# A change to a kernel

A Trainium2 kernel in raw Bass. Each change is traced through the code before it is run; then its result is given, and at the end why.

## The inputs

From the reference program:

~~~python
kernel_name = 'mk_gnn_ffn_d1_gnn_r32_45f451'
~~~

The reference program's inputs, by name, type and shape:

~~~text
x: float32 [3125, 256]
src: int32 [50000]
dst: int32 [50000]
edge_weight: float32 [50000]
L0_gnn_W1: float32 [256, 256]
L0_gnn_b1: float32 [256]
L0_gnn_W2: float32 [256, 256]
L0_gnn_b2: float32 [256]
L0_gnn_eps: float32 [1]
L0_gnn_offset: float32 [256]
L0_gnn_scale: float32 [256]
L0_ffn_Wr: float32 [256, 8]
L0_ffn_br: float32 [8]
L0_ffn_ln_g: float32 [8, 256]
L0_ffn_ln_b: float32 [8, 256]
L0_ffn_W1: float32 [8, 256, 1024]
L0_ffn_b1: float32 [8, 1024]
L0_ffn_W2: float32 [8, 1024, 256]
L0_ffn_b2: float32 [8, 256]
~~~

## The kernel

This version passes the check below. Parts that the changes do not touch are left out, as marked.

~~~python
from contextlib import ExitStack
import numpy as np
import concourse.bass as bass
from concourse import mybir
ALU = mybir.AluOpType
ACT = mybir.ActivationFunctionType
AX_X = mybir.AxisListType.X
F32 = mybir.dt.float32
F16 = mybir.dt.float16
BF16 = mybir.dt.bfloat16
I32 = mybir.dt.int32
U32 = mybir.dt.uint32
U8 = mybir.dt.uint8
P = 128
def moe_gnn_program(nc, x, src, dst, edge_weight, gW1, gb1, gW2, gb2, geps, goffset, gscale,
                    Wr, br, ln_g, ln_b, W1, b1, W2, b2, sum_d):
    N, D = x.shape
    E = src.shape[0]
    NE, _, H = W1.shape
    KC, HC = D // P, H // P
    NT = (N + P - 1) // P
# ... lines 22 to 34 left out
    assert max(SN) <= P and all(t % HB == 0 for t in T0)
# ... lines 36 to 43 left out
    BIG = float(1 << 20)
# ... lines 45 to 47 left out
    KTOP = 2
    LN_EPS, GNN_EPS = 1e-5, 1e-10
    RC = KTOP * NT
    FT = (N * KTOP + NE * (P - 1)) // P
# ... lines 52 to 55 left out
    assert WE == 2 * HC * D
    LATE = (4, 5, 6, 0, 1, 2, 7, 3)
    G = 5
    assert NT % G == 0
    xl_d = nc.dram_tensor("xl_d", (N, 2 * D), F16, kind="Internal").ap()
    xn_d = nc.dram_tensor("xn_d", (N + P, D), F32, kind="Internal").ap()
    biasrow_d = nc.dram_tensor("biasrow_d", (3, D), BF16, kind="Internal").ap()
    with ExitStack() as ctx:
# ... lines 64 to 67 left out
        bank = [ctx.enter_context(nc.psum_tensor(f"bank{i}", [P, 512], F32)) for i in range(8)]
        Wall = sb("Wall", [P, 2 * NE * WE], F16)
# ... lines 70 to 77 left out
        def weights(at, const, n):
            return Wbytes[:, bass.ds(at + 2 * const, 2 * n)].bitcast(F16)
# ... lines 80 to 84 left out
        x_parts = f32view(Wall, w2f + NT * D, NT * D).bitcast(F16).rearrange("p (t d) -> p t d", d=2 * D)
        ring = f32view(Wall, 2 * w2f - RING * D, RING * D).bitcast(F16)
# ... lines 87 to 90 left out
        at = w2f + (NT + 1) * D
# ... lines 92 to 96 left out
        assert at + D <= 2 * w2f - RING * D
        at = 0
        e_oh = []
        for k in range(2):
            e_oh.append(f32view(Wall, at, CMAX * NB // 2).bitcast(F16).rearrange("p (b t) -> p b t", b=NB))
# ... lines 102 to 104 left out
        for k in range(3):
            spread_d.append(f32view(Wall, at, RG * NB // 2).bitcast(F16)[0:N2, :].rearrange("p (b t) -> p b t", b=NB))
            at += RG * NB // 2
        blk_rep = f32view(Wall, at, RG * NB // 2).bitcast(F16).rearrange("p (b t) -> p b t", b=NB)
        own_rep = f32view(Wall, at + RG * NB // 2, RG * NB // 2).bitcast(F16)[0:N2, :].rearrange("p (b t) -> p b t", b=NB)
# ... lines 110 to 113 left out
        base_h = f32view(Wall, at, P // 2).bitcast(F16)[0:N2, :]
        at += P // 2
        unit_h = f32view(Wall, at, P // 2).bitcast(F16)[0:N2, :]
        own_h = f32view(Wall, at + P // 2, P // 2).bitcast(F16)[0:N2, 0:NB]
# ... lines 118 to 121 left out
        pay_h = [w.bitcast(F16).rearrange("p (c two) -> p c two", two=2) for w in pay]
        at += 2 * (EC + 1)
        lane_h, step_h = (f32view(Wall, at + k * (EC + 1) // 2, (EC + 1) // 2).bitcast(F16) for k in range(2))
        at += EC + 1
        assert EC % 2 == 1
        lo_hot, hi_hot = (f32view(Wall, at + k * SR * P // 2, SR * P // 2).bitcast(F16)
# ... lines 128 to 134 left out
        blk_h = f32view(Wall, at, (EC + 1) // 2).bitcast(F16)[:, 0:EC]
# ... lines 136 to 145 left out
        sel = f32view(Wall, at, P).bitcast(F16)[0:NB, :]
        at += P
        after = f32view(Wall, at, P).bitcast(F16)[0:NB, :]
# ... lines 149 to 154 left out
        assert at <= w2f
# ... lines 156 to 158 left out
        down_h, delta_h = (small25[:, k:k + 1].bitcast(F16)[:, 0:1] for k in range(14, 16))
# ... lines 160 to 164 left out
        assert at <= w2f
        rec_all = gbuf[:, :, :].rearrange("p a d -> p (a d)")
        rec_i = rec_all[:, 0:EC].bitcast(I32)
        at = EC + 1
        rec_key, rec_w = (rec_all[:, at + k * STEPS // 2:at + (k + 1) * STEPS // 2].bitcast(F16) for k in range(2))
        rec_lo = rec_all[:, at + STEPS:at + STEPS + STEPS // 2].bitcast(F16)
        at += STEPS + STEPS // 2
        above_big = rec_all[:, at:at + P // 2].bitcast(BF16)
        assert at + P // 2 <= 6 * D
# ... lines 174 to 177 left out
        Sw = RB[:, NT * D - SWF:NT * D].bitcast(F16).rearrange("p (s k h n c) -> p s k h n c", s=SWB, k=2, h=HB // 2, c=2)
        rep = RB[:, NT * D - SWF - TABF - REPF:NT * D - SWF - TABF].bitcast(F16).rearrange("p (n c) -> p n c", c=2)
        blk_tab, slot_tab = (RB[0:1, NT * D - SWF - lo:NT * D - SWF - hi].bitcast(I32) for lo, hi in ((STEPS, 0), (TABF, STEPS)))
        xs = [RA[:, q * D:(q + 1) * D] for q in range(XR)]
        at = XR * D
        xhi, xlo, hhi, hlo, h32, ysb = [], [], [], [], [], []
        for q in range(2):
            for lst, n in ((xhi, D // 2), (xlo, D // 2), (hhi, H // 2), (hlo, H // 2)):
                lst.append(RA[:, at:at + n].bitcast(F16))
# ... lines 187 to 191 left out
        assert at <= NT * D
# ... lines 193 to 196 left out
        aggT, h1T, xT = ([rec_all[:, (2 * k + q) * D:(2 * k + q + 1) * D] for q in range(2)] for k in range(3))
        xT = xT + aggT
# ... lines 199 to 203 left out
        iota_f = sb("iota_f", [P, P], F32)
        iota_h = sb("iota_h", [P, 256], F16)
        tile_at = sb("tile_at", [P, NT], F32)
        part_i = sb("part_i", [P, 1], F32)
        zero_h = sb("zero_h", [P, 256], F16)
        one_h = sb("one_h", [P, 1], F16)
        one_b = sb("one_b", [3, P], BF16)
        w_scale = sb("w_scale", [P, 1], F32)
        w_back = sb("w_back", [P, 1], F32)
        small = sb("small", [P, 4 * P], F32)
        exp_tab = sb("exp_tab", [1, FT // XR], I32)
        exp_row = sb("exp_row", [1, FT + XR + FT // XR], F32)
        biasT = sb("biasT", [P, P], F32)
        b1T = sb("b1T", [P, NE * HC], F32)
        gb2raw = sb("gb2raw", [P, KC], F32)
        gb2parts = sb("gb2parts", [P, 3, KC], BF16)
        b2_tab = stage[:, 0:NE * D]
        spare = sb("spare", [P, 1], F32)
        slot_tok = sb("slot_tok", [P, FT], I32)
        slot_gate = sb("slot_gate", [P, FT], F32)
        eps1 = sb("eps1", [P, 1], F32)
        Wr_sb = sb("Wr_sb", [P, KC, NE], F32)
        br_bc = sb("br_bc", [P, NE], F32)
        lnt = sb("lnt", [P, 4, NT], F32)
        rstd = sb("rstd", [P, NT], F32)
        nmr = sb("nmr", [P, NT], F32)
        mean1 = sb("mean1", [P, NT], F32)
        warm = sb("warm", [P, 1], F32)
        ends = sb("ends", [P, 1], F32)
        stats = small[:, 0:NT * 6].rearrange("p (t s) -> p t s", s=6)
        at = NT * 6
        cnt, cprev, first = (small[:, at + 32 * k:at + 32 * (k + 1)] for k in range(3))
        at += 96
        room_i, room_f = small[:, at:at + 33].bitcast(I32), small[:, at + 34:at + 67]
        at += 68
        past = small[0:32, at:at + P].bitcast(F16)
        assert at + P <= 4 * P
        last_tab = small[0:1, 0:EC].bitcast(I32)
        rows_in = stage[:, 0:P]
        e_key, e_idx = (stage[:, (k + 1) * 400:(k + 1) * 400 + EC].bitcast(I32) for k in range(2))
        ew = stage[:, 1200:1200 + EC]
# ... lines 245 to 260 stand in the diff
        pos_n = rslice(3, RC).bitcast(I32)
        SCH = RC // 5
        assert SCH % 2 == 0
        slot_lo = RB[:, 0:RC * P // 2].bitcast(BF16).rearrange("p (h n c) -> p h n c", n=P, c=2)
        at = RC * P // 2
        slot_hi = RB[:, at:at + RC * FT].bitcast(BF16).rearrange("p (h k n c) -> p h k n c", k=2, n=FT, c=2)
        assert at + RC * FT <= NT * D
        GTF = SCH * 3 * FT // 2
        gt_homes = [RB[:, at + GTF * c:at + GTF * (c + 1)] for c in range(3)]
        assert at + 3 * GTF <= NT * D
        gt_homes += [RA[:, 4 * P * 8 + GTF * c:4 * P * 8 + GTF * (c + 1)] for c in range(RC // SCH - 3)]
        slot_gt = [home.bitcast(BF16).rearrange("p (h k n c) -> p h k n c", k=3, n=FT, c=2) for home in gt_homes]
        rep_b = biasT[:, :].bitcast(BF16).rearrange("p (n c) -> p n c", c=2)
        lo_b, hi_b, tile_b, node_b, gate_1, gate_2, gate_3 = (
            rt[:, 1800 + 25 * k:1800 + 25 * k + RC // 2].bitcast(BF16) for k in range(7))
        gate_left = rt[:, 1975:1975 + RC]
        down_p = rt[:, 2040:2041]
        slot_none = rt[:, 450:450 + FT]
        edges_in = sem("edges_in")
        x_group = [sem(f"x_group{g}") for g in range(NT // G)]
        oh_built = sem("oh_built")
        col_counts = sem("col_counts")
        totals_ready = sem("totals_ready")
        block_starts = sem("block_starts")
        pairs_ready = sem("pairs_ready")
        pair_ends = sem("pair_ends")
        codes_ready = sem("codes_ready")
        code_row = sem("code_row")
        steps_ready = sem("steps_ready")
        spread_built = sem("spread_built")
        place_mm = sem("place_mm")
        place_taken = sem("place_taken")
        eps_in = sem("eps_in")
        w_peak = sem("w_peak")
        w_rows = sem("w_rows")
        w_tops = sem("w_tops")
        scale_ready = sem("scale_ready")
        scale_mm = sem("scale_mm")
        hi_rows = sem("hi_rows")
        xl_rows = sem("xl_rows")
        sums_done = sem("sums_done")
# ... lines 302 to 311 left out
        var_ready = sem("var_ready")
        root_done = sem("root_done")
# ... lines 314 to 318 left out
        dve_step = sem("dve_step")
# ... lines 320 to 358 left out
        h2_relu = sem("h2_relu")
# ... lines 360 to 366 left out
        lg_mm = sem("lg_mm")
# ... lines 368 to 405 left out
        def turned_in(t):
            if t < DEEP + 2:
                return t % 2, t - 2
            return t % 4, t - 4
# ... lines 410 to 417 left out
        def rank_ticks(c):
# ... lines 419 to 426 left out
            assert at["words"] <= whole - 3 and at["take"] - at["place"] <= 2 * every
# ... lines 428 to 434 left out
        assert max(CONV_AT) < CH[-1]
# ... lines 436 to 448 left out
        def _(sp):
# ... lines 450 to 467 left out
            sp.dma_start(Wr_sb[:, :, :], Wr.rearrange("(c p) e -> p c e", p=P)).then_inc(small_in, 16)
            sp.dma_start(br_bc[:, :], br.partition_broadcast(P)).then_inc(small_in, 16)
# ... lines 470 to 561 left out
        def _(pool):
            steps = [0]
            def link(ins):
                steps[0] += 1
                ins.then_inc(pool_step, 1)
                pool.wait_ge(pool_step, steps[0])
# ... lines 568 to 579 left out
            pool.tensor_copy(iota_f[:, :], iota_i[:, 0:P])
# ... lines 581 to 591 left out
            link(pool.tensor_scalar(down_n, part_i[0:NB, :], -1.0, float(NB), ALU.mult, ALU.add))
# ... lines 593 to 597 left out
            pool.tensor_scalar(tile_at[:, :], iota_i[:, 0:NT], float(P), None, ALU.mult)
            pool.tensor_scalar(spare[:, :], part_i[:, :], float(N + 1), None, ALU.add)
# ... lines 600 to 602 left out
            link(pool.memset(unit_h[32:N2, :], float(1 << LOW)))
# ... lines 604 to 613 left out
            link(pool.tensor_copy(own_rep, own_h.rearrange("p (b a) -> p b a", a=1).to_broadcast([N2, NB, RG])))
            link(pool.tensor_copy(blk_rep, iota_h[:, 0:NB].rearrange("p (b a) -> p b a", a=1).to_broadcast([P, NB, RG])))
# ... lines 616 to 680 left out
        def _(pe):
            mm = nc.tensor.matmul
# ... lines 683 to 686 left out
            misc = bank[7]
            ranks = bank[6]
            one_h32 = one_h[0:32, :]
            def column_counts(c, k):
                pe.wait_ge(oh_built, sum(groups(j) for j in range(c)) + k + 1)
                for t in group_cols(c, k):
                    m = mm(ranks[0:NB, t:t + 1], e_oh[c % 2][:, :, t], one_h[:, 0:1], start=True, stop=True)
                m.then_inc(col_counts, 1)
            def starts_of_blocks(c):
                pe.wait_ge(totals_ready, c + 1)
                mm(ranks[0:NB, 160:161], above[0:NB, 0:NB], incl[:, CH[c] - 1:CH[c]], start=True, stop=True).then_inc(block_starts, 1)
            def ends_of_pairs(c):
                pe.wait_ge(pairs_ready, c + 1)
                mm(ranks[0:NB, 164:165], upto[0:NB, 0:NB], pairs_n, start=True, stop=True).then_inc(pair_ends, 1)
            def row_of_codes(c):
                pe.wait_ge(codes_ready, c + 1)
                mm(ranks[0:1, 192:192 + SN[c]], down_h, sel[:, 0:SN[c]], start=True, stop=True)
                mm(ranks[0:1, 320:320 + SN[c]], delta_h, sel[:, 0:SN[c]], start=True, stop=True)
                mm(ranks[0:SN[c], 450:451], sel[:, 0:SN[c]], delta_h, start=True, stop=True).then_inc(code_row, 1)
            def places(c, k):
# ... lines 707 to 713 left out
                mm(o, above_big[:, :], e_oh[c % 2][:, :, cols[0]:cols[-1] + 1], start=True, stop=False)
                mm(o, unit_h, spread_d[n % 3][:, :, 0:len(cols)], start=False, stop=True).then_inc(place_mm, 1)
# ... lines 716 to 729 left out
            def sort_step(c, k):
# ... lines 731 to 736 left out
                mm(bank[0][:, 0:PAY * SN[c]], lo_hot[:, n // HB % 2, n % HB // 2, :, n % 2],
                   hi_word[:, s, 0:2 * SN[c]].bitcast(F16), start=k == 0, stop=k == CH[c] - 1).then_inc(sort_mm, 1)
            def turn_indices(c):
                pe.wait_ge(idx_out, c + 1)
                nc.tensor.transpose(misc[0:SN[c], 0:P], idx_s[:, 0:SN[c]], ident[:, :]).then_inc(idx_turned, 1)
            def indices_by_tile(c):
                pe.wait_ge(idx_back, c + 1)
                mm(misc[0:1, 256:256 + CH[c]], ones[0:SN[c], 0:1], tile_hot[c % 2][0:SN[c], 0:CH[c]], start=True, stop=True)
                mm(misc[:, P:P + CH[c]], idx_t[0:SN[c], :], tile_hot[c % 2][0:SN[c], 0:CH[c]], start=True, stop=True).then_inc(idx_mm, 1)
# ... lines 746 to 754 left out
            def agg_step(c, i):
# ... lines 756 to 766 left out
                mm(o, high, ring[:, bass.ds(at, D)], start=True, stop=False)
                mm(o, low, ring[:, bass.ds(at, D)], start=False, stop=False)
                mm(o, high, ring[:, bass.ds(at + D, D)], start=False, stop=True).then_inc(agg_mm, 1)
            def ln_b_product(j):
# ... lines 771 to 775 left out
                for hc in range(HC // 2):
                    for kc in range(KC):
                        w = kc * H + (HC // 2 * a + hc) * P
                        m = mm(misc[:, hc:hc + 1], stages[load % 2][:, w:w + P],
                               biasT[:, 80 + KC * e + kc:81 + KC * e + kc], start=kc == 0, stop=kc == KC - 1)
# ... lines 781 to 785 left out
            mm(misc[0:1, 0:P], w_max[:, 0:1], ident[:, :], start=True, stop=True).then_inc(w_rows, 1)
            ends_of_pairs(0)
            pe.wait_ge(w_tops, 1)
            mm(misc[:, 200:201], ones[0:1, :], w_top, start=True, stop=True).then_inc(scale_mm, 1)
# ... lines 790 to 795 left out
            nc.tensor.transpose(misc[:, 0:P], rows_in, ident[:, :]).then_inc(bias_mm, 1)
# ... lines 797 to 821 left out
            for n in range(-2, NT + 2 * G + 4):
                t = n + 2
                if 0 <= t < NT:
                    if t >= 2:
                        pe.wait_ge(t_out, t - 1)
                    pe.wait_ge(acc_sum, t + 1)
                    for kc in range(KC):
                        m = nc.tensor.transpose(bank[t % 2][:, kc * P:kc * P + P], acc[:, t, kc * P:kc * P + P], ident[:, :])
                    m.then_inc(t_mm, 1)
                t = n - 2 * G - 2
                if 0 <= t < NT:
                    normalised(pe, t)
                    k, last = turned_in(t)
                    if k >= 2 and last < DEEP:
                        pe.wait_ge(t_out, NT)
                    elif last >= 0:
                        pe.wait_ge(r_out, last + 1)
                    for kc in range(KC):
                        m = nc.tensor.transpose(bank[(5, 6, 0, 1)[k]][:, kc * P:kc * P + P], xn[:, t, kc * P:kc * P + P], ident[:, :])
                    m.then_inc(r_mm, 1)
                t = n + 1
                if 0 <= t < NT:
                    pe.wait_ge(t_out, t + 1)
                    if t >= 2:
                        pe.wait_ge(h1_out, KC * (t - 1))
                    for oc in range(KC):
                        for kc in range(KC):
                            m = mm(bank[2 + t % 2][:, oc * P:oc * P + P], gw1[:, kc, oc * P:oc * P + P],
                                   aggT[t % 2][:, kc * P:kc * P + P], start=kc == 0, stop=kc == KC - 1)
                    m.then_inc(h1_mm, 1)
                t = n
                if 0 <= t < NT:
                    pe.wait_ge(h1_out, KC * (t + 1))
                    if t >= 1:
                        pe.wait_ge(h2_relu, t)
                    mm(bank[4][:, 0:D], one_b[:, :], gb2_rows, start=True, stop=False)
                    for kc in range(KC):
                        m = mm(bank[4][:, 0:D], h1T[t % 2][:, kc * P:kc * P + P], gw2[:, kc, :],
                               start=False, stop=kc == KC - 1)
                    m.then_inc(h2_mm, 1)
                t = n - 2 * G - 4
                if 0 <= t < NT:
                    pe.wait_ge(r_out, t + 1)
                    for kc in range(KC):
                        m = mm(misc[:, t * NE:(t + 1) * NE], xT[turned_in(t)[0]][:, kc * P:kc * P + P], Wr_sb[:, kc, :],
                               start=kc == 0, stop=kc == KC - 1)
                    m.then_inc(lg_mm, 1)
            pe.wait_ge(counts_ready, 1)
            mm(misc[:, 0:NE], above[:, :], cnt[:, 0:NE], start=True, stop=True)
            mm(misc[:, 32:32 + NE], ones[:, :], cnt[:, 0:NE], start=True, stop=True)
            mm(misc[0:NE, 64:65], cnt[:, 0:NE], ones[:, 0:1], start=True, stop=True).then_inc(counts_mm, 1)
            pe.wait_ge(room_ready, 1)
            mm(misc[0:NE, 96:97], upto[0:NE, 0:NE], room_f[0:NE, 32:33], start=True, stop=True).then_inc(ends_mm, 1)
            pe.wait_ge(past_ready, 1)
            mm(misc[0:1, 128:128 + FT], one_h32[0:NE, :], past[0:NE, 0:FT], start=True, stop=True).then_inc(table_mm, 1)
            for c in range(RC):
                if c % SCH == 0:
                    pe.wait_ge(slot_hi_built, c // SCH + 1)
                m = mm(bank[0][:, 0:2 * FT], slot_lo[:, c // 2, :, c % 2],
                       slot_hi[:, c // 2, :, :, c % 2].rearrange("p k n -> p (k n)"), start=c == 0, stop=c == RC - 1)
            m.then_inc(slots_mm, 1)
            def turn(t, q, n):
                pe.wait_ge(xs_in[q], 16 * n)
                pe.wait_ge(fx_split, t + 1)
                for kc in range(KC):
                    m = nc.tensor.transpose(bank[6 + q % 2][:, kc * P:kc * P + P], xs[q][:, kc * P:kc * P + P], ident[:, :])
                m.then_inc(ft_mm, 1)
            def experts(group):
                word = pe.value_load(exp_tab[0:1, bass.ds(group, 1)], min_val=0, max_val=NE ** (XR + 2) - 1)
                return [(word // NE ** k) % NE for k in range(XR + 2)]
            def up_part(t, q, e, hc):
                if hc == 0:
                    pe.wait_ge(fx_split, 2 + t + 1)
                if hc % 4 == 0:
                    pe.wait_ge(gelu_done, 2 * t + hc // 4 + 1)
                o = bank[2 * q + hc // 4][:, (hc % 4) * P:(hc % 4) * P + P]
                for kc in range(KC):
                    w = [weights(e, (part * KC + kc) * H + hc * P, P) for part in range(2)]
                    xh, xo = xhi[q][:, kc * P:kc * P + P], xlo[q][:, kc * P:kc * P + P]
                    mm(o, w[0], xh, start=kc == 0, stop=False)
                    mm(o, w[0], xo, start=False, stop=False)
                    m = mm(o, w[1], xh, start=False, stop=kc == KC - 1)
                if hc % 4 == 3:
                    m.then_inc(up_mm, 1)
            def down_part(t, q, e, hc):
                if hc == 0:
                    pe.wait_ge(y_out, t + 1)
                    pe.wait_ge(h_split, 2 + t + 1)
                w = weights(e, W2BASE + hc * 2 * D, 2 * D)
                hh, hl = hhi[q][:, hc * P:hc * P + P], hlo[q][:, hc * P:hc * P + P]
                if hc == HC - 1:
                    mm(bank[4 + q][:, 0:D], hl, weights(e, W2BASE + hc * 2 * D, D), start=False, stop=False)
                m = mm(bank[4 + q][:, 0:2 * D], hh, w, start=hc == 0, stop=hc == HC - 1)
                if hc < HC - 1:
                    mm(bank[4 + q][:, 0:D], hl, weights(e, W2BASE + hc * 2 * D, D), start=False, stop=False)
# ... lines 917 to 932 left out
            assert HC == 8
# ... lines 934 to 937 left out
            for c in range(RC):
                if c % SCH == 0:
                    pe.wait_ge(slot_gate_built, c // SCH + 1)
                m = mm(bank[5][:, 0:3 * FT], slot_lo[:, c // 2, :, c % 2],
                       slot_gt[c // SCH][:, c % SCH // 2, :, :, c % 2].rearrange("p k n -> p (k n)"),
                       start=c == 0, stop=c == RC - 1)
# ... lines 944 to 963 left out
        def _(act):
            act.nop().then_inc(gelu_done, 4)
            def root(nth, lo, hi):
                act.wait_ge(var_ready, nth)
                act.activation(rstd[:, lo:hi], lnt[:, 2, lo:hi], ACT.Sqrt).then_inc(root_done, 1)
            passed = lambda t: x_parts[:, t, 0:D].bitcast(BF16)
            for t in range(NT):
                if t % G == 0:
                    act.wait_ge(x_group[t // G], 32 if t // G == NT // G - 1 else 16)
                last = act.activation(passed(t), x_in[:, t, :], ACT.Copy, accum_out=lnt[:, 3, t:t + 1])
            last.then_inc(sums_done, 1)
            act.wait_ge(sums_done, 1)
            act.activation(lnt[:, 0, :], lnt[:, 3, :], ACT.Copy, scale=-1.0 / D).then_inc(sums_done, 1)
            act.wait_ge(sums_done, 2)
            for t in range(NT):
                last = act.activation(passed(t), x_in[:, t, :], ACT.Square, bias=lnt[:, 0, t:t + 1], accum_out=lnt[:, 1, t:t + 1])
# ... lines 980 to 982 left out
            for t in range(NT):
                act.activation(x_parts[:, t, 0:D], x_in[:, t, :], ACT.Identity, scale=rstd[:, t:t + 1], bias=nmr[:, t:t + 1]
# ... lines 985 to 987 left out
            act.activation(eps1[:, :], eps1[:, :], ACT.Copy, bias=1.0).then_inc(act_step, 1)
# ... lines 989 to 1008 left out
            def w1_high(e, a, load):
                act.wait_ge(staged[load % 2], 16 * (load // 2 + 1))
                if e == NE - 1:
                    assert load % 2 == 0
# ... lines 1013 to 1029 left out
                    act.wait_ge(w_done, len(CONV) + j)
                w2_high(j // 2, j % 2)
            act.wait_ge(agg_added, STEPS)
            for n in range(-2, NT + 2 * G + 4):
                t = n + 2
                if 0 <= t < NT:
                    act.wait_ge(t_mm, t + 1)
                    if t >= 2:
                        act.wait_ge(h1_mm, t - 1)
                    act.activation(aggT[t % 2], bank[t % 2][:, 0:D], ACT.Copy, scale=w_back[:, 0:1]).then_inc(t_out, 1)
                t = n - 2 * G - 3
                if 0 <= t < NT:
                    act.wait_ge(r_mm, t + 1)
                    k, last = turned_in(t)
                    if k >= 2 and last < DEEP:
                        act.wait_ge(h1_mm, NT)
                    elif last >= 0:
                        act.wait_ge(lg_mm, last + 1)
                    act.activation(xT[k], bank[(5, 6, 0, 1)[k]][:, 0:D], ACT.Copy).then_inc(r_out, 1)
                t = n + 1
                if 0 <= t < NT:
                    act.wait_ge(h1_mm, t + 1)
                    if t >= 2:
                        act.wait_ge(h2_mm, t - 1)
                    for oc in range(KC):
                        act.activation(h1T[t % 2][:, oc * P:oc * P + P], bank[2 + t % 2][:, oc * P:oc * P + P], ACT.Relu,
                                       bias=biasT[:, 96 + oc:97 + oc]).then_inc(h1_out, 1)
                t = n
                if t > 0 and t % G == 0 and t <= NT + G:
                    g = t // G - 1
                    root(2 + g, G * max(g - 1, 0), min(G * (g + 1), NT))
                if 0 <= t < NT:
                    act.wait_ge(h2_mm, t + 1)
                    act.activation(h2[:, t, :], bank[4][:, 0:D], ACT.Relu).then_inc(h2_relu, 1)
                if n in LATE_AT:
                    late(LATE_AT[n])
                if n in (NT + 1, NT + G + 1):
                    g = n // G - 2
                    act.wait_ge(xn_coef, g + 1)
                    for v in range(G * g, G * (g + 1)):
                        if by_act(v):
                            act.activation(xn[:, v, :], x1[:, v, :], ACT.Identity, scale=rstd[:, v:v + 1], bias=nmr[:, v:v + 1]
                                           ).then_inc(norm_act, 1)
            act.wait_ge(var_ready, 3 + NT // G)
            act.activation(lnt[:, 1, :], lnt[:, 3, :], ACT.Sqrt).then_inc(root_done, 1)
            act.wait_ge(top_ready, 1)
            act.activation(gate[:, 1, :], r_e, ACT.Exp).then_inc(exp_done, 1)
            act.wait_ge(h2_mm, NT)
            act.wait_ge(x1_done, NT)
            for j in range(2):
                late(2 * len(LATE) - 2 + j)
            act.activation(warm[:, :], eps1[:, :], ACT.Gelu)
            def x_high(t, q):
                act.wait_ge(ft_mm, 2 + t + 1)
                act.wait_ge(up_mm, 2 * t + 2)
                act.activation(xhi[q], bank[6 + q][:, 0:D], ACT.Copy).then_inc(fx_hi, 1)
            def expert_word(group):
                return act.value_load(exp_tab[0:1, bass.ds(group, 1)], min_val=0, max_val=NE ** (XR + 2) - 1)
            def gelu(t, q, word, k):
                e = act.snap((word // NE ** k) % NE * HC)
                act.wait_ge(h_split, t + 1)
                for hb in range(2):
                    act.wait_ge(up_mm, 4 + 2 * t + hb + 1)
                    for hc in range(HC // 2 * hb, HC // 2 * (hb + 1)):
                        m = act.activation(h32[q][:, hc * P:hc * P + P], bank[2 * q + hb][:, (hc % 4) * P:(hc % 4) * P + P],
                                           ACT.Gelu, bias=b1T[:, bass.ds(e + hc, 1)], scale=1.0 / WSCALE)
                    m.then_inc(gelu_done, 1)
            def y_scale(t, q):
                act.wait_ge(y_out, 2 + t + 1)
                act.activation(ysb[q], ysb[q], ACT.Copy, scale=slot_gate[:, bass.ds(t, 1)]).then_inc(y_scaled, 1)
            x_high(0, 0)
            x_high(1, 1)
            word = expert_word(0)
            gelu(0, 0, word, 0)
            x_high(2, 0)
            gelu(1, 1, word, 1)
            with act.Fori(0, FT // XR - 1) as i:
                word = expert_word(i)
                for q in range(XR):
                    x_high(XR * i + q + 3, (q + 1) % 2)
                    gelu(XR * i + q + 2, q % 2, word, q + 2)
                    y_scale(XR * i + q, q % 2)
            word = expert_word(FT // XR - 1)
            for q in range(XR):
                t = FT - XR + q
                if t + 3 < FT:
                    x_high(t + 3, (t + 3) % 2)
                if t + 2 < FT:
# ... lines 1118 to 1120 left out
        def _(dve):
            steps = [0]
            def link(ins):
                steps[0] += 1
                ins.then_inc(dve_step, 1)
                dve.wait_ge(dve_step, steps[0])
# ... lines 1127 to 1135 left out
            def column_hots(c, k):
                cols = group_cols(c, k)
                n, c0 = len(cols), T0[c] + k * RG
                number = blk_rep[:, :, 0:n] if c else iota_h[:, 0:NB].rearrange("p (b a) -> p b a", a=1).to_broadcast([P, NB, n])
                dve.tensor_tensor(e_oh[c % 2][:, :, cols[0]:cols[-1] + 1], number,
                                  blk_h[:, c0:c0 + n].rearrange("p (a t) -> p a t", a=1).to_broadcast([P, NB, n]),
                                  ALU.is_equal).then_inc(oh_built, 1)
# ... lines 1143 to 1163 left out
            def codes(c):
# ... lines 1165 to 1170 left out
                link(dve.tensor_scalar(shift_n, delta_n, float(1 << SHIFT), None, ALU.mult))
# ... lines 1172 to 1177 left out
                link(dve.scalar_tensor_tensor(out=sel[:, 0:S], in0=iota_h[0:NB, 0:S], scalar=ends_n, in1=after[:, 0:S],
                                              op0=ALU.is_lt, op1=ALU.mult))
                dve.nop().then_inc(codes_ready, 1)
            def step_table(c):
# ... lines 1182 to 1184 left out
                link(dve.tensor_scalar(blk_tab[:, SB[c]:SB[c] + S], ranks[0:1, 192:192 + S], -float(D), float(NB * D), ALU.mult, ALU.add))
# ... lines 1186 to 1188 left out
                link(dve.tensor_scalar(row_i[:, 0:S], row_t[:, 0:S], float(C - 1), float(T0[c]), ALU.min, ALU.add))
# ... lines 1190 to 1192 left out
                for k in range(PACK - 2, -1, -1):
                    link(dve.scalar_tensor_tensor(out=slot_tab[:, h] if k == 0 else four[:, :, k], in0=four[:, :, k + 1],
                                                  scalar=float(RING), in1=four[:, :, k], op0=ALU.mult, op1=ALU.add))
                if c >= 2:
                    dve.wait_ge(idx_mm, c - 1)
                link(dve.tensor_scalar(tile_hot[c % 2][0:S, 0:C], iota_f[0:S, 0:C], tile_col[0:S, :], None, ALU.is_equal))
                dve.nop().then_inc(steps_ready, 1)
            def spread(c, k):
# ... lines 1201 to 1204 left out
                own = own_rep[:, :, 0:w] if c else own_h.rearrange("p (b a) -> p b a", a=1).to_broadcast([N2, NB, w])
                dve.tensor_tensor(spread_d[n % 3][:, :, 0:w], own,
                                  base_h[:, cols[0]:cols[-1] + 1].rearrange("p (a t) -> p a t", a=1).to_broadcast([N2, NB, w]),
                                  ALU.mult).then_inc(spread_built, 1)
            def take_places(c, k):
# ... lines 1210 to 1212 left out
                dve.tensor_reduce(pos_f[:, cols[0]:cols[-1] + 1], bank[4 + n % 2][:, 0:w * NB].rearrange("p (b t) -> p t b", b=NB),
                                  AX_X, ALU.max).then_inc(place_taken, 1)
            def lanes(c):
# ... lines 1216 to 1219 left out
                link(dve.tensor_scalar(lane_h[:, c0:c0 + C], pos_j[:, 0:C], float(P), None, ALU.add))
                link(dve.tensor_scalar(pos_j[:, 0:C], pos_i[:, 0:C], 7, P - 1, ALU.arith_shift_right, ALU.bitwise_and))
                link(dve.tensor_scalar(pos_i[:, 0:C], pos_i[:, 0:C], SHIFT, None, ALU.arith_shift_right))
                link(dve.scalar_tensor_tensor(out=step_h[:, c0:c0 + C], in0=pos_j[:, 0:C], scalar=float(P), in1=pos_i[:, 0:C],
# ... lines 1224 to 1245 left out
            def moments(lo, hi):
                m0, v0, m1, v1 = (stats[:, lo:hi, k] for k in (1, 2, 4, 5))
                mean, dev, var = (lnt[:, k, lo:hi] for k in range(3))
# ... lines 1249 to 1258 left out
            def coefficients(nth, lo, hi):
                dve.wait_ge(root_done, nth)
                refine(rstd[:, lo:hi], lnt[:, 2, lo:hi], lnt[:, 1, lo:hi])
                link(dve.scalar_tensor_tensor(out=nmr[:, lo:hi], in0=lnt[:, 0, lo:hi], scalar=-0.5, in1=rstd[:, lo:hi],
# ... lines 1263 to 1265 left out
            def node_and_index(at):
                link(dve.tensor_scalar(blk_i[:, at], e_key[:, at], P - 1, None, ALU.bitwise_and))
                dve.tensor_scalar(pay_h[0][:, at, 1], blk_i[:, at], float(P), None, ALU.add)
                link(dve.tensor_scalar(off_zero[:, at], e_idx[:, at], float(KOFF), float(P), ALU.is_ge, ALU.mult))
                dve.scalar_tensor_tensor(out=pay_h[1][:, at, 1], in0=e_idx[:, at], scalar=-float(KOFF), in1=off_zero[:, at],
# ... lines 1271 to 1276 left out
            dve.tensor_reduce(w_max[:, 0:1], ew, AX_X, ALU.max)
            link(dve.tensor_reduce(w_max[:, 1:2], ew, AX_X, ALU.min))
# ... lines 1279 to 1283 left out
            link(dve.tensor_reduce(w_top, bank[7][0:1, 0:P], AX_X, ALU.max))
# ... lines 1285 to 1301 left out
            def variances():
                dve.wait_ge(squares_done, 1)
                link(dve.tensor_scalar(lnt[:, 2, :], lnt[:, 1, :], 1.0 / D, LN_EPS, ALU.mult, ALU.add))
                dve.nop().then_inc(var_ready, 1)
            def scale_and_shift():
                dve.wait_ge(root_done, 1)
                refine(rstd[:, :], lnt[:, 2, :], lnt[:, 1, :])
                link(dve.tensor_scalar(rstd[:, :], rstd[:, :], XSCALE, None, ALU.mult))
                link(dve.tensor_tensor(nmr[:, :], lnt[:, 0, :], rstd[:, :], ALU.mult))
# ... lines 1311 to 1320 left out
            def sort_batch(j, w):
# ... lines 1322 to 1324 left out
                number = lambda rows: rep[:, 0:rows, :].rearrange("p (a n) c -> p a n c", a=1).to_broadcast([P, h, rows, 2])
                along = lambda a, rows: (a[:, n:n + 2 * h].rearrange("p (h a c) -> p h a c", a=1, c=2)
                                         .to_broadcast([P, h, rows, 2]))
                if j >= 2:
                    dve.wait_ge(sort_mm, n - HB)
                dve.tensor_tensor(hi_hot[:, s, 0:h, 0:SN[c], :], number(SN[c]), along(step_h, SN[c]), ALU.is_equal
                                  ).then_inc(steps_built, 1)
                dve.tensor_tensor(lo_hot[:, s, 0:h, :, :], number(P), along(lane_h, P), ALU.is_equal).then_inc(lanes_built, 1)
# ... lines 1333 to 1349 left out
            def indices(c):
                C, c0 = CH[c], T0[c]
                dve.wait_ge(idx_mm, c + 1)
                link(dve.tensor_scalar(step_f[:, 0:C], bank[7][:, P:P + C], 0.0, -float(P), ALU.is_gt, ALU.mult))
                link(dve.scalar_tensor_tensor(out=rec_i[:, c0:c0 + C], in0=bank[7][:, P:P + C], scalar=float(KOFF), in1=step_f[:, 0:C],
                                              op0=ALU.add, op1=ALU.add))
                dve.nop().then_inc(recs_taken, 1)
                link(dve.tensor_tensor_scan(row_t[:, 0:C], ones[0:1, 0:C], bank[7][0:1, 256:256 + C], float(SB[c]), ALU.mult, ALU.add))
# ... lines 1358 to 1381 left out
            def sw_batch(j):
                n, s = j * HB, j % SWB
                number = rep.rearrange("p (a n) c -> p a n c", a=1).to_broadcast([P, HB // 2, P, 2])
                along = lambda a: (a[:, n:n + HB].rearrange("p (h a c) -> p h a c", a=1, c=2)
                                   .to_broadcast([P, HB // 2, P, 2]))
# ... lines 1387 to 1389 left out
                link(dve.tensor_tensor(low, number, along(rec_key), ALU.is_equal))
# ... lines 1391 to 1467 left out
            for n in range(NT + G + 1):
# ... lines 1469 to 1480 left out
                if n < NT:
                    dve.wait_ge(h2_relu, n + 1)
# ... lines 1483 to 1494 left out
                if n % G == G - 1:
# ... lines 1496 to 1498 left out
                    if g < NT // G:
                        w = slice(G * g, G * (g + 1))
                        link(dve.tensor_scalar(mean1[:, w], lnt[:, 0, w], 0.5, None, ALU.mult))
                        link(dve.tensor_scalar(lnt[:, 2, w], lnt[:, 2, w], GNN_EPS, None, ALU.add))
                    if g:
                        w = slice(G * (g - 1), G * g)
                        v_, u_ = lnt[:, 2, w], lnt[:, 3, w]
                        link(dve.tensor_scalar(u_, v_, LN_EPS, None, ALU.add))
                        link(dve.scalar_tensor_tensor(out=v_, in0=u_, scalar=LN_EPS, in1=v_, op0=ALU.mult, op1=ALU.add))
                        link(dve.reciprocal(u_, u_))
                        link(dve.tensor_tensor(u_, u_, v_, ALU.mult))
                    dve.nop().then_inc(var_ready, 1)
            dve.nop().then_inc(var_ready, 1)
            dve.wait_ge(h1_out, KC * NT)
            link(dve.tensor_copy(rep_b, iota_h[:, 0:P].rearrange("p (n a) -> p n a", a=1).to_broadcast([P, P, 2])))
            dve.wait_ge(root_done, 3 + NT // G)
            refine(lnt[:, 1, :], lnt[:, 3, :], lnt[:, 2, :])
            link(dve.tensor_tensor(lnt[:, 1, :], lnt[:, 1, :], lnt[:, 3, :], ALU.mult))
            def place(nth, B, T, oh, cum, work, S, pos, table, misc=bank[7]):
                flat = oh.rearrange("p b t -> p (b t)")
                cflat = cum.rearrange("p b t -> p (b t)")
                link(dve.tensor_tensor_scan(cflat, one_h[:, 0:1].to_broadcast([P, B * T]), flat, 0.0, ALU.mult, ALU.add))
                link(dve.tensor_copy(cprev[:, 1:B], cum[:, 0:B - 1, T - 1]))
                link(dve.memset(cprev[:, 0:1], 0.0))
                link(dve.tensor_tensor(cnt[:, 0:B], cum[:, :, T - 1], cprev[:, 0:B], ALU.subtract))
                dve.nop().then_inc(counts_ready, 1)
                dve.wait_ge(counts_mm, nth)
                link(dve.tensor_scalar(room_i[:, 0:B], misc[:, 32:32 + B], float(P - 1), None, ALU.add))
                link(dve.tensor_scalar(room_i[0:B, 32:33], misc[0:B, 64:65], float(P - 1), None, ALU.add))
                link(dve.tensor_scalar(room_i[:, 0:B], room_i[:, 0:B], -P, None, ALU.bitwise_and))
                link(dve.tensor_scalar(room_i[0:B, 32:33], room_i[0:B, 32:33], -P, None, ALU.bitwise_and))
                link(dve.tensor_copy(room_f[:, 0:B], room_i[:, 0:B]))
                link(dve.tensor_copy(room_f[0:B, 32:33], room_i[0:B, 32:33]))
                link(dve.tensor_tensor_scan(first[:, 0:B], ones[:, 0:B], room_f[:, 0:B], 0.0, ALU.mult, ALU.add))
                link(dve.tensor_tensor(first[:, 0:B], first[:, 0:B], room_f[:, 0:B], ALU.subtract))
                link(dve.tensor_tensor(first[:, 0:B], first[:, 0:B], misc[:, 0:B], ALU.add))
                dve.nop().then_inc(room_ready, 1)
                link(dve.scalar_tensor_tensor(out=first[:, 0:B], in0=first[:, 0:B], scalar=-1.0, in1=cprev[:, 0:B],
                                              op0=ALU.add, op1=ALU.subtract))
                for b in range(B):
                    m = dve.scalar_tensor_tensor(out=work[:, b, :], in0=cum[:, b, :], scalar=first[:, b:b + 1], in1=oh[:, b, :],
                                                 op0=ALU.add, op1=ALU.mult)
                link(m)
                link(dve.tensor_reduce(pos, work.rearrange("p b t -> p t b"), AX_X, ALU.add))
                dve.wait_ge(ends_mm, nth)
                link(dve.tensor_scalar(ends[0:B, :], misc[0:B, 96:97], 1.0 / P, None, ALU.mult))
                link(dve.tensor_scalar(past[0:B, 0:S], iota_h[0:B, 0:S], ends[0:B, 0:1], None, ALU.is_ge))
                dve.nop().then_inc(past_ready, 1)
# ... lines 1547 to 1568 stand in the diff
                  FT, r_posf, exp_row[:, 0:FT])
            link(dve.tensor_copy(pos_n, r_posf))
            link(dve.tensor_scalar(pos_n, pos_n, P - 1, None, ALU.bitwise_and))
            link(dve.tensor_copy(pos_lo, pos_n))
            dve.tensor_scalar(down_p, part_i[:, :], 1.0, None, ALU.add)
            link(dve.tensor_tensor(pos_hi, r_posf, pos_lo, ALU.subtract))
            dve.tensor_copy(lo_b, pos_lo)
            link(dve.tensor_scalar(hi_b, pos_hi, 1.0 / P, None, ALU.mult))
            dve.wait_ge(exp_done, 1)
            link(dve.tensor_scalar(gate[:, 0, :], gate[:, 1, :], 1.0, None, ALU.add))
            link(dve.reciprocal(gate[:, 0, :], gate[:, 0, :]))
            link(dve.tensor_tensor(gate[:, 1, :], gate[:, 1, :], gate[:, 0, :], ALU.mult))
            link(dve.memset(exp_row[:, FT:FT + XR], 0.0))
            digit = [exp_row[:, k:k + FT].rearrange("p (g k) -> p g k", k=XR)[:, :, 0] for k in range(XR + 2)]
            words = exp_row[:, FT + XR:]
            for k in range(XR + 1, 0, -1):
                link(dve.scalar_tensor_tensor(out=exp_tab[:, :] if k == 1 else words, in0=digit[XR + 1] if k == XR + 1 else words,
                                              scalar=float(NE), in1=digit[k - 1], op0=ALU.mult, op1=ALU.add))
            for k in range(KTOP):
                dve.tensor_scalar(node_b[:, k * NT:(k + 1) * NT], r_ok, down_p, None, ALU.mult)
                dve.tensor_tensor(tile_b[:, k * NT:(k + 1) * NT], tile_at[:, 0:NT], r_ok, ALU.mult)
                link(dve.tensor_tensor(gate[:, k, :], gate[:, k, :], r_ok, ALU.mult))
            dve.wait_ge(rows_stored, STORES)
            HC2 = SCH // 2
            number = lambda rows: rep_b[:, 0:rows, :].rearrange("p (a n) c -> p a n c", a=1).to_broadcast([P, HC2, rows, 2])
            def per(a, c, rows):
                col = a[:, c * SCH:(c + 1) * SCH]
                return col.rearrange("p (h a c) -> p h a c", a=1, c=2).to_broadcast([P, HC2, rows, 2])
            for c in range(RC // SCH):
                h = slice(c * HC2, (c + 1) * HC2)
                link(dve.tensor_tensor(slot_hi[:, h, 1, :, :], number(FT), per(hi_b, c, FT), ALU.is_equal))
                dve.tensor_tensor(slot_hi[:, h, 0, :, :], slot_hi[:, h, 1, :, :], per(tile_b, c, FT), ALU.mult)
                dve.tensor_tensor(slot_lo[:, h, :, :], number(P), per(lo_b, c, P), ALU.is_equal)
                dve.tensor_tensor(slot_hi[:, h, 1, :, :], slot_hi[:, h, 1, :, :], per(node_b, c, FT), ALU.mult
                                  ).then_inc(slot_hi_built, 1)
            flat = gate.rearrange("p k t -> p (k t)")
            link(dve.tensor_copy(gate_1, flat))
            link(dve.tensor_tensor(gate_left, flat, gate_1, ALU.subtract))
            link(dve.tensor_copy(gate_2, gate_left))
            link(dve.tensor_tensor(gate_3, gate_left, gate_2, ALU.subtract))
# ... lines 1609 to 1611 left out
            link(dve.tensor_scalar(slot_none[:, 0:FT], slot_gate[:, :], 0.5, spare[:, 0:1], ALU.is_lt, ALU.mult))
# ... lines 1613 to 1617 left out
            def gate_hots(c):
                gt = slot_gt[c]
                link(dve.tensor_tensor(gt[:, :, 0, :, :], number(FT), per(hi_b, c, FT), ALU.is_equal))
# ... lines 1621 to 1655 left out
            for c in range(2, RC // SCH):
# ... lines 1657 to 1691 left out
~~~

## The check

Each version is built for the chip and then run in the instruction-level simulator with its race detector on. The run must end, and the outputs must be finite and agree with the reference within bounds. A version can fail by a data race, a semaphore race, a deadlock, NaN or inf, wrong values, a read of memory that it has not written, or a refusal by the build. The simulator fills memory that was never written with NaN and refuses most reads of bytes that still belong to an earlier tile.

## Change 1, to the kernel above

~~~diff
--- before.py
+++ after.py
@@ -245,16 +245,14 @@
         rt = gbuf[:, :, :].rearrange("p a d -> p (a d)")
         def rslice(k, n):
             return rt[:, 200 * k:200 * k + n]
-        lg = rslice(0, NT * NE).rearrange("p (t e) -> p t e", e=NE)
-        eq = rslice(1, NT * NE).rearrange("p (t e) -> p t e", e=NE)
-        cand = rslice(2, NT * NE).rearrange("p (t e) -> p t e", e=NE)
-        topv = rslice(3, 2 * NT).rearrange("p (k t) -> p k t", k=2)
-        topi = rslice(4, 2 * NT).rearrange("p (k t) -> p k t", k=2)
-        r_ok = rslice(5, NT)
+        assert 6 * D == 1536
+        lg, eq, cand = (rt[:, at:at + NT * NE].rearrange("p (t e) -> p t e", e=NE) for at in (512, 712, 1800))
+        topv, topi = (rt[:, at:at + 2 * NT].rearrange("p (k t) -> p k t", k=2) for at in (912, 962))
+        r_oh = rt[:, 1536:1536 + NE * RC // 2].bitcast(F16)
+        r_ok = rt[:, 1740:1740 + NT]
         r_e = rslice(6, NT)
-        gate = rt[:, 900:900 + 2 * NT].rearrange("p (k t) -> p k t", k=2)
-        r_oh = rt[:, 1400:1400 + NE * RC // 2].bitcast(F16)
-        r_cum = rt[:, 1600:1600 + NE * RC // 2].bitcast(F16)
+        gate = rt[:, 1250:1250 + 2 * NT].rearrange("p (k t) -> p k t", k=2)
+        r_cum = rt[:, 1300:1300 + NE * RC // 2].bitcast(F16)
         r_pos = rt[:, 0:NE * RC]
         r_posf = rslice(2, RC)
         pos_hi, pos_lo = (rt[:, 450 + 50 * k:450 + 50 * k + RC] for k in range(2))
@@ -1547,22 +1545,29 @@
                 dve.wait_ge(table_mm, nth)
                 link(dve.tensor_scalar(table, misc[0:1, 128:128 + S], float(B - 1), None, ALU.min))
                 return table
-            dve.wait_ge(lg_mm, NT)
-            bc_e = lambda a: a.rearrange("p (t a) -> p t a", a=1).to_broadcast([P, NT, NE])
-            e_row = iota_f[:, 0:NE].rearrange("p (a e) -> p a e", a=1).to_broadcast([P, NT, NE])
             oh = r_oh.rearrange("p (b t) -> p b t", b=NE)
-            link(dve.tensor_tensor(lg, bank[7][:, 0:NT * NE].rearrange("p (t e) -> p t e", e=NE), bc_e(lnt[:, 1, :]), ALU.mult))
-            link(dve.tensor_tensor(lg, lg, br_bc[:, :].rearrange("p (a e) -> p a e", a=1).to_broadcast([P, NT, NE]), ALU.add))
             link(dve.tensor_scalar(r_ok, tile_at[:, 0:NT], part_i[:, 0:1], float(N), ALU.add, ALU.is_lt))
-            for k in range(KTOP):
-                link(dve.tensor_reduce(topv[:, k, :], lg, AX_X, ALU.max))
-                link(dve.tensor_tensor(eq, lg, bc_e(topv[:, k, :]), ALU.is_lt))
-                link(dve.scalar_tensor_tensor(out=cand, in0=eq, scalar=float(NE), in1=e_row, op0=ALU.mult, op1=ALU.add))
-                link(dve.tensor_reduce(topi[:, k, :], cand, AX_X, ALU.min))
-                link(dve.tensor_tensor(eq, e_row, bc_e(topi[:, k, :]), ALU.is_equal))
-                if k == 0:
-                    link(dve.scalar_tensor_tensor(out=lg, in0=eq, scalar=-3.0e38, in1=lg, op0=ALU.mult, op1=ALU.add))
-                link(dve.tensor_tensor(oh[:, :, k * NT:(k + 1) * NT].rearrange("p b t -> p t b"), eq, bc_e(r_ok), ALU.mult))
+            def choose(lo, hi):
+                w = hi - lo
+                bc_e = lambda a: a[:, lo:hi].rearrange("p (t a) -> p t a", a=1).to_broadcast([P, w, NE])
+                e_row = iota_f[:, 0:NE].rearrange("p (a e) -> p a e", a=1).to_broadcast([P, w, NE])
+                bias = br_bc[:, :].rearrange("p (a e) -> p a e", a=1).to_broadcast([P, w, NE])
+                lg_, eq_, cand_ = (a[:, lo:hi, :] for a in (lg, eq, cand))
+                dve.wait_ge(lg_mm, hi)
+                link(dve.tensor_tensor(lg_, bank[7][:, lo * NE:hi * NE].rearrange("p (t e) -> p t e", e=NE),
+                                       bc_e(lnt[:, 1, :]), ALU.mult))
+                link(dve.tensor_tensor(lg_, lg_, bias, ALU.add))
+                for k in range(KTOP):
+                    link(dve.tensor_reduce(topv[:, k, lo:hi], lg_, AX_X, ALU.max))
+                    link(dve.tensor_tensor(eq_, lg_, bc_e(topv[:, k, :]), ALU.is_lt))
+                    link(dve.scalar_tensor_tensor(out=cand_, in0=eq_, scalar=float(NE), in1=e_row, op0=ALU.mult, op1=ALU.add))
+                    link(dve.tensor_reduce(topi[:, k, lo:hi], cand_, AX_X, ALU.min))
+                    link(dve.tensor_tensor(eq_, e_row, bc_e(topi[:, k, :]), ALU.is_equal))
+                    if k == 0:
+                        link(dve.scalar_tensor_tensor(out=lg_, in0=eq_, scalar=-3.0e38, in1=lg_, op0=ALU.mult, op1=ALU.add))
+                    link(dve.tensor_tensor(oh[:, :, k * NT + lo:k * NT + hi].rearrange("p b t -> p t b"), eq_, bc_e(r_ok), ALU.mult))
+            choose(0, NT - G)
+            choose(NT - G, NT)
             link(dve.tensor_tensor(r_e, topv[:, 1, :], topv[:, 0, :], ALU.subtract))
             dve.nop().then_inc(top_ready, 1)
             place(1, NE, RC, oh, r_cum.rearrange("p (b t) -> p b t", b=NE), r_pos.rearrange("p (b t) -> p b t", b=NE),
~~~

### Trace

1. The diff, in order.
 - Scratch views in `rt` (flat `gbuf`) move: `lg`, `eq`, `cand` to 512, 712, 1800; `topv`, `topi` to 912, 962; `r_oh` to 1536; `r_ok` to 1740; `gate` to 1250; `r_cum` to 1300. `assert 6 * D == 1536` is new.
 - The single `dve.wait_ge(lg_mm, NT)` goes. `r_ok` is now computed before any `lg_mm` wait.
 - `choose(lo, hi)` waits `lg_mm >= hi`, reads `bank[7][:, lo*NE:hi*NE]` and fills `oh`. It is called for (0, NT-G) and (NT-G, NT).

2. Sizes. The assert gives D = 256 and so KC = 2. The old strides of 200 for `NT*NE`, and node views spaced 25 apart holding `RC//2` words, fit NT = 25, NE = 8, RC = 50, G = 5; these numbers are used below. The calls are then `choose(0, 20)` and `choose(20, 25)`, reading bank 7 columns 0..159 and 160..199.

3. Do the new views overlap each other? `lg` is 512..711, `eq` 712..911, `topv` 912..961, `topi` 962..1011, `r_oh` 1536..1735 (8*50/2 = 200 words), `r_ok` 1740..1764, `cand` 1800..1999. `r_e` is 1200..1224, `gate` 1250..1299, `r_cum` 1300..1499. All are disjoint. `r_pos` 0..399, `r_posf` 400..449, `pos_hi` 450..499 and `pos_lo` 500..549 come after selection; the last meets only the dead `lg`. `lo_b` and its fellows from 1800 meet only the dead `cand`. This closes.

4. Do the early writes hit operands of matmuls still running? `aggT` is 0..511, `h1T` 512..1023, `xT[0:2]` 1024..1535, and `xT = xT + aggT` reuses 0..511. The logit matmuls still to run read only 0..511 and 1024..1535. `choose(0, 20)` writes 512..1011, 1536..1735 and 1800..1999, and `r_ok` is at 1740. None touches a live `xT`. The `h1T` space is free: DVE has passed `dve.wait_ge(h2_relu, n + 1)` up to 25, and ACT issues that relu after `act.wait_ge(h2_mm, t + 1)`. This closes.

5. `r_e` at 1200 lies inside `xT[0]`. It is written after `choose(20, 25)`, whose `dve.wait_ge(lg_mm, hi)` is 25, so every logit matmul has completed. `gate`, `r_cum` and `r_pos` follow. ACT's Exp writes `gate[:, 1, :]` only after `top_ready`, which follows the linked `r_e`. This closes.

6. Operands and indices. `bc_e(topv[:, k, :])` slices lo:hi from a 25-wide row, giving w = 20 or 5 broadcast to [P, w, 8]. `oh[:, :, k*25+lo : k*25+hi]` covers 0..19 and 20..24 for k = 0, then 25..44 and 45..49 for k = 1; together all 50 columns are written before `place` scans them. Each DVE instruction has at most one PSUM input. `r_ok` reads `tile_at` and `part_i`, pool constants from the start of the kernel. The links keep every read after its write. Values match the old loop tile by tile, since every reduction is along e. No fault here.

7. Semaphores. `lg_mm` is incremented by PE alone, one per tile, in order. Waits at 20 and 25 are reached without help from DVE beyond what the old wait needed, so no new cycle is visible.

8. Which PE work can remain when `choose(0, 20)` reads bank 7? PE issues `mm(misc[:, t * NE:(t + 1) * NE], xT[turned_in(t)[0]]...` with `misc = bank[7]`. For t = 24 it writes columns 192..199. At `lg_mm = 20`, tiles 20..24 may remain: columns 160..199, all 128 partitions. The columns differ from 0..159, but the bank and all four quadrants are the same. The Trainium skill's PSUM page states that a TensorE write against a VectorE access in one bank and quadrant collides even at disjoint columns, and that the hardware does not arbitrate.

9. Does another wait order those writes before the DVE read? DVE first passes `dve.wait_ge(root_done, 3 + NT // G)` = 8. That last increment is ACT's Sqrt after its loop. In the loop ACT executed `act.wait_ge(lg_mm, last + 1)` for `xT` reuse. At t = 24, `turned_in` gives last = 20 (for t past `DEEP + 2`), so the wait is `lg_mm >= 21`. Hence tiles 0..20 are ordered before the read.

10. Tiles 21..24: PE starts each after `pe.wait_ge(r_out, t + 1)`, and ACT's `r_out` for t = 24 precedes the Sqrt. That orders the start condition of the matmul, not its completion, before `root_done`. No other printed DVE wait names `lg_mm`; `h1_out`, `h2_relu` and `root_done` all come from ACT. So up to four tiles' matmuls into bank 7 are unordered with the DVE read of columns 0..159. The old wait at 25 was the line that closed this.

11. How close in time? After the last `r_out` PE has two short matmuls, while ACT runs a Sqrt and DVE runs `refine`, a multiply and `r_ok` first. An actual overlap is therefore narrow on the usual schedule. A detector that reasons from semaphores would still see the pair as unordered; one that compares only bytes, or only times, would see nothing.

12. Weighing. Aliasing, values, shapes and semaphores close. What stays open is one pair: PE writing `misc[:, 168:200]` against DVE reading `bank[7][:, 0:160]`, the same bank and quadrants, with only `lg_mm >= 21` known. The forecast is a PSUM bank conflict reported as a data race, with real doubt because the bytes are disjoint and the timing gap favours completion.

Verdict before the run: it fails with a data race (chance of passing: 42 in 100).

### Result

The version failed with a data race.

~~~text
PsumBankConflict: PSUM bank conflict (core 0): DVE READ(bank7) and the earlier PE WRITE(bank7) both use PSUM bank 7, partitions 0-31, and nothing orders them: the earlier instruction is PE instruction #2778 and engine DVE is only synchronized with PE instructions through #2772.
Prior Instruction I-19345 :  PE Matmult out=[dt.float32@bank7_set+192:[[512, 128], [1, 8]]] in=[dt.float32@Wr_sb_set+8:[[16, 128], [1, 8]], dt.float32@gbuf_set+1152:[[2048, 128], [1, 128]]] start_tensor_calc=False stop_tensor_calc=True tile_size=(128, 128) tile_position=(0, 0)  update:S[lg_mm]++1
Current Instruction I-29401 : DVE TensorTensor wait:S[lg_mm]>=20 out=[dt.float32@gbuf_set+512:[[2048, 128], [1, 160]]] in=[dt.float32@bank7_set:[[512, 128], [1, 160]], dt.float32@lnt_set+25:[[100, 128], [1, 20], [0, 8]]] op=AluOpType.mult  update:S[dve_step]++1
~~~

## Trying a fix

Steps 8 to 10 found this: PE #2778, into column 192, is tile 24's last logit matmul; DVE I-29401 reads columns 0..159 of bank 7 with `lg_mm>=20`. PE is covered only through #2772. The second band needs another bank; `bank[4]` has been drained by ACT's last `h2` relu.

~~~diff
--- before.py
+++ after.py
@@ -862,5 +862,5 @@
                     pe.wait_ge(r_out, t + 1)
                     for kc in range(KC):
-                        m = mm(misc[:, t * NE:(t + 1) * NE], xT[turned_in(t)[0]][:, kc * P:kc * P + P], Wr_sb[:, kc, :],
+                        m = mm(bank[7 if t < NT - G else 4][:, t * NE:(t + 1) * NE], xT[turned_in(t)[0]][:, kc * P:kc * P + P], Wr_sb[:, kc, :],
                                start=kc == 0, stop=kc == KC - 1)
                     m.then_inc(lg_mm, 1)
@@ -1555,5 +1555,5 @@
                 lg_, eq_, cand_ = (a[:, lo:hi, :] for a in (lg, eq, cand))
                 dve.wait_ge(lg_mm, hi)
-                link(dve.tensor_tensor(lg_, bank[7][:, lo * NE:hi * NE].rearrange("p (t e) -> p t e", e=NE),
+                link(dve.tensor_tensor(lg_, bank[7 if hi < NT else 4][:, lo * NE:hi * NE].rearrange("p (t e) -> p t e", e=NE),
                                        bc_e(lnt[:, 1, :]), ALU.mult))
                 link(dve.tensor_tensor(lg_, lg_, bias, ALU.add))
~~~

Tiles 20..24 now write `bank[4]`, so the first read of bank 7 needs only the 20 counted tiles. PE's `r_out` wait for tile 20 follows ACT's last relu of `bank[4]`, and `counts_ready` holds later PE work behind both reads. Columns and counts stay unchanged. The remaining risk is a left-out reader of `bank[4]`, or a left-out user of the moved scratch from 1536 upward that the first fault hid; both seem unlikely. Chance of passing: 86 in 100.

The patched version passed the check.

The run confirms that moving the second band's logits to `bank[4]` removes the conflict, and no second fault showed; the patched version was not run on a chip. It is a cure: PE no longer writes logits into bank 7 during the first read, and no wait was added. The split stays whole; the price is a second bank. By the printed lines `bank[2]` or `bank[3]`, drained by ACT's last `h1T` relus, would also serve; neither was run, and a left-out user of those banks could rule one out.

## Why change 1 failed

The deciding rule is the Trainium skill's, on its PSUM page: a TensorE write and a VectorE read in one bank and quadrant collide even at disjoint columns, unarbitrated, and the colliding read mostly returns wrong data. Before the change `dve.wait_ge(lg_mm, NT)` held the read back past every logit matmul. On a chip the fault needs the two to overlap in time; how often they do was not measured.

The trace in hindsight. The forecast was right. Step 8 decided it, with the shared bank and quadrants despite different columns; steps 9 and 10 then looked for another ordering.

Step 10 is false for tile 21: "up to four tiles' matmuls into bank 7 are unordered". The number is three, tiles 22..24, because ACT's `r_mm` wait for tile 24 covers transposes that PE issues after tile 21's logits. The six matmuls of tiles 22..24 fit the gap from #2772 to #2778. Step 12 repeats the slip: "`misc[:, 168:200]`" should be 176:200, and "only `lg_mm >= 21` known" should be tiles 0..21 complete.

Step 9 rested on `DEEP`, which is left out. `gbuf_set+1152` does not test it, because both returns of `turned_in` give `xT[0]` for tile 24; the gap does, because last = 22 would have ordered tile 22's logits too. The result settles step 11's doubt: the checker reports unordered same-bank accesses on disjoint bytes. The patched version passed, so the moved scratch hid no fault that the check finds.

To carry over. When one wait for a whole batch of matmuls is split so that VectorE or ScalarE starts on the first part, check whether any remaining matmul that nothing else orders writes the same PSUM bank in a quadrant that is being read, whatever its columns.
